# A change to a kernel

A Trainium2 kernel in raw Bass. Each change is traced through the code before it is run; then its result is given, and at the end why.

## The inputs

From the reference program:

~~~python
kernel_name = 'mk_adaln_d1_jaxref_r4_15fa87'
_drawn_inputs = setup_inputs
def setup_inputs(seed: int=0):
    np.random.seed(seed)
    _w = jnp.asarray
    def _L0_attn_setup():
        import jax, jax.numpy as jnp
        import numpy as np
        import math
        B, L, D, H = (32, 128, 1024, 32)
        HD = D // H
        key = jax.random.key(seed)
        ks = jax.random.split(key, 9)
        s = 1.0 / math.sqrt(D)
        return {'x': jax.random.normal(ks[0], (B, L, D), jnp.float32), 'Wq': jax.random.normal(ks[1], (D, D), jnp.float32) * s, 'bq': jax.random.normal(ks[2], (D,), jnp.float32) * s, 'Wk': jax.random.normal(ks[3], (D, D), jnp.float32) * s, 'bk': jax.random.normal(ks[4], (D,), jnp.float32) * s, 'Wv': jax.random.normal(ks[5], (D, D), jnp.float32) * s, 'bv': jax.random.normal(ks[6], (D,), jnp.float32) * s, 'Wo': jax.random.normal(ks[7], (D, D), jnp.float32) * s, 'bo': jax.random.normal(ks[8], (D,), jnp.float32) * s}
    _L0_attn_in = _L0_attn_setup()
    def _L0_ffn_setup():
        import jax, jax.numpy as jnp
        import numpy as np
        LORA_SCALE = 16.0 / jnp.sqrt(16.0)
        TOP_K = 2
        key = jax.random.key(seed)
        k1, k2, k3, k4 = jax.random.split(key, 4)
        B_, S, D, O, E, R = (4, 512, 1024, 1024, 4, 16)
        x = jax.random.normal(k1, (B_, S, D), dtype=jnp.float32)
        router_w = jax.random.normal(k2, (E, D), dtype=jnp.float32) * 0.02
        A = jax.random.normal(k3, (E, R, D), dtype=jnp.float32) * 0.02
        B = jax.random.normal(k4, (O,), dtype=jnp.float32)
        B = jax.random.normal(k4, (E, O, R), dtype=jnp.float32) * 0.02
        return {'x': x, 'router_w': router_w, 'A': A, 'B': B}
    _L0_ffn_in = _L0_ffn_setup()
    _L0_c = _w((lambda *s: np.random.randn(*s).astype(np.float32) * 0.05)(4, 1024))
    _L0_wmod = _w((lambda *s: np.random.randn(*s).astype(np.float32) * 0.05)(1024, 6 * 1024) * 1024 ** (-0.5))
    _d = {'L0_attn_x': _L0_attn_in['x'], 'L0_attn_Wq': _L0_attn_in['Wq'], 'L0_attn_bq': _L0_attn_in['bq'], 'L0_attn_Wk': _L0_attn_in['Wk'], 'L0_attn_bk': _L0_attn_in['bk'], 'L0_attn_Wv': _L0_attn_in['Wv'], 'L0_attn_bv': _L0_attn_in['bv'], 'L0_attn_Wo': _L0_attn_in['Wo'], 'L0_attn_bo': _L0_attn_in['bo'], 'L0_ffn_router_w': _L0_ffn_in['router_w'], 'L0_ffn_A': _L0_ffn_in['A'], 'L0_ffn_B': _L0_ffn_in['B'], 'L0_c': _L0_c, 'L0_wmod': _L0_wmod}
    _x0 = _d['L0_attn_x']
    _d['L0_attn_x'] = jax.random.normal(jax.random.fold_in(jax.random.key(seed), 1), (4, 1024, 1024), dtype=_x0.dtype)
    del _x0
    return _d
def setup_inputs(seed=0):
    import zlib
    import numpy as np
    out = dict(_drawn_inputs(seed))
    spreads = {}
    factors = {'L0_attn_bq': 61.738, 'L0_attn_bk': 64.0, 'L0_attn_bv': 6.779, 'L0_attn_bo': 7.477}
    for name, (base, spread) in spreads.items():
        noise = np.random.default_rng([zlib.crc32(name.encode()), seed]).standard_normal(out[name].shape)
        drawn = base * np.exp(spread * noise) if base else spread * noise
        out[name] = jnp.asarray(drawn.astype(out[name].dtype))
    for name, factor in factors.items():
        out[name] = (out[name] * factor).astype(out[name].dtype)
    return out
~~~

## The kernel

This version passes the check below. Parts that the changes do not touch are left out, as marked.

~~~python
from contextlib import ExitStack
import numpy as np
import concourse.bass as bass
from concourse import mybir
F32 = mybir.dt.float32
F32R = mybir.dt.float32r
BF16 = mybir.dt.bfloat16
ALU = mybir.AluOpType
ACT = mybir.ActivationFunctionType
AX = mybir.AxisListType
P = 128
BANK = 512
# ... lines 13 to 16 left out
def wait_apart(eng, sem, value, tally):
    eng.wait_ge(sem, value)
    eng.sem_inc(tally, 1)
class Chain:
    def __init__(self, eng, sem, tally, base=0):
        self.eng, self.sem, self.tally, self.value = eng, sem, tally, base
    def link(self, ins):
        ins.then_inc(self.sem, 1)
        self.value = self.value + 1
        wait_apart(self.eng, self.sem, self.value, self.tally)
def adaln_block(nc, x, Wq, bq, Wk, bk, Wv, bv, Wo, bo, router_w, lora_a, lora_b, c, wmod, out):
    NB, L, D = x.shape
    KT = D // P
    TT = L // P
    HD = D // HEADS
    HG = P // HD
    E, R, _ = lora_a.shape
    ER = E * R
    NR = ER + E
# ... lines 36 to 40 left out
    assert HD == 32 and L == 1024 and D == 1024
    gate_rows = nc.dram_tensor("gate_rows", [NB, 2, D], F32).ap()
    mod_rows = nc.dram_tensor("mod_rows", [NB, 6 * D], F32).ap()
    w_cols = nc.dram_tensor("w_cols", [3, KT, P, D], F32).ap()
# ... lines 45 to 49 left out
    with ExitStack() as top:
        def keep(name, shape, dt=F32):
            return top.enter_context(nc.sbuf_tensor(name, shape, dt))
        ident = keep("ident", [P, P])
# ... lines 54 to 57 left out
        up_t = keep("up_t", [ER, D])
        tally = top.enter_context(nc.semaphore("tally"))
        with ExitStack() as early:
            xn = early.enter_context(nc.sbuf_tensor("xn", [P, TT, D], F32))
# ... lines 62 to 70 left out
def prepare(nc, s):
    tally = s["tally"]
    (NB, D, KT, NR, ER, E, R, ident, bias_col, mod1_col, silu_c, down_t, up_t, mod_rows) = (
        s[n] for n in "NB D KT NR ER E R ident bias_col mod1_col silu_c down_t up_t mod_rows".split())
    MC = 2 * D // BANK
    CB = NB * KT
    MR = 2 * KT * NB
    with ExitStack() as ctx:
        def sb(name, shape, dt=F32):
            return ctx.enter_context(nc.sbuf_tensor(name, shape, dt))
        def sem(name):
            return ctx.enter_context(nc.semaphore(name))
        c_in = sb("c_in", [CB, P])
        bias_in = sb("bias_in", [3 * KT, P])
        down_in = sb("down_in", [NR, D])
        up_in = sb("up_in", [P, KT, ER])
# ... lines 87 to 102 left out
        def _(sp):
# ... lines 104 to 106 left out
            sp.dma_start(down_in[0:ER, :], s["lora_a"].rearrange("e r d -> (e r) d")).then_inc(small_loaded, 16)
            sp.dma_start(down_in[ER:NR, :], s["router_w"]).then_inc(small_loaded, 16)
            lb = s["lora_b"].rearrange("e (t p) r -> e p t r", p=P)
            for e in range(E):
                sp.dma_start(up_in[:, :, e * R:(e + 1) * R], lb[e]).then_inc(small_loaded, 16)
            for k in range(KT):
                sp.dma_start(wm[:, k], wm_view[:, k, 0:2 * D]).then_inc(wm_loaded[k], 16)
# ... lines 114 to 118 left out
            for b in range(0, NB, 2):
                sp.dma_start(mod1_in[b * 2 * KT:(b + 1) * 2 * KT, :], mod_rows[b, 0:2 * D].rearrange("(r p) -> r p", p=P)).then_inc(mod_loaded, 16)
        @block.gpsimd
        def _(pool):
            nc.gpsimd.memset(ident[:], 0.0).then_inc(ident_ready, 1)
            pool.wait_ge(ident_ready, 1)
            nc.gpsimd.affine_select(out=ident[:], in_=ident[:], compare_op=ALU.not_equal, fill=1.0, base=0,
                                    pattern=[[-1, P]], channel_multiplier=1).then_inc(ident_ready, 1)
        @block.tensor
        def _(pe):
            pe.wait_ge(ident_ready, 2)
            pe.wait_ge(small_loaded, 16 * (6 + E))
            nc.tensor.transpose(ps_small[:, 0:CB], c_in[:], ident[0:CB, 0:CB])
            nc.tensor.transpose(ps_small[:, P:P + 3 * KT], bias_in[:], ident[0:3 * KT, 0:3 * KT]).then_inc(small_done, 1)
            pe.wait_ge(silu_ready, 1)
            for k in range(KT):
                pe.wait_ge(small_copied, k + 1)
                nc.tensor.transpose(ps_small[:, 0:NR], down_in[:, k * P:(k + 1) * P], ident[0:NR, 0:NR])
                nc.tensor.transpose(ps_small[0:ER, P:2 * P], up_in[:, k], ident[:]).then_inc(small_done, 1)
# ... lines 138 to 145 left out
            nc.tensor.transpose(ps_small[:, 0:MR], mod1_in[:], ident[0:MR, 0:MR]).then_inc(small_done, 1)
        @block.scalar
        def _(act):
# ... lines 149 to 154 left out
            for b in range(1, NB, 2):
                act.dma_start(mod1_in[b * 2 * KT:(b + 1) * 2 * KT, :], mod_rows[b, 0:2 * D].rearrange("(r p) -> r p", p=P)).then_inc(mod_loaded, 16)
        @block.vector
        def _(dve):
            chain = Chain(dve, dve_chain, tally)
            dve.wait_ge(silu_exp, 1)
            chain.link(nc.vector.tensor_scalar_add(silu_e[:], silu_e[:], 1.0))
            chain.link(nc.vector.reciprocal(silu_r[:], silu_e[:]))
            nc.vector.tensor_tensor(silu_c[:].rearrange("p k b -> p b k"), ps_small[:, 0:CB].rearrange("p (b k) -> p b k", b=NB),
                                    silu_r[:].rearrange("p (b k) -> p b k", b=NB), ALU.mult).then_inc(silu_ready, 1)
            chain.link(nc.vector.tensor_copy(bias_col[:], ps_small[:, P:P + 3 * KT]))
            dve.sem_inc(small_copied, 1)
            for k in range(KT):
                dve.wait_ge(small_done, k + 2)
                chain.link(nc.vector.tensor_copy(down_t[:, k], ps_small[:, 0:NR]))
                nc.vector.tensor_copy(up_t[:, k * P:(k + 1) * P], ps_small[0:ER, P:2 * P]).then_inc(small_copied, 1)
# ... lines 171 to 177 left out
            chain.link(nc.vector.tensor_copy(col[:, :, 0], src[:, :, 0]))
            chain.link(nc.vector.tensor_scalar_add(col[:, :, 1], src[:, :, 1], 1.0))
def project(nc, s):
    tally = s["tally"]
    (xn, x_loaded, load_x, NB, L, D, KT, TT, QC, NG, ident, bias_col, mod1_col, silu_c, mod_rows, w_cols, qk_split, v_tok) = (
        s[n] for n in "xn x_loaded load_x NB L D KT TT QC NG ident bias_col mod1_col silu_c mod_rows w_cols qk_split v_tok".split())
# ... lines 184 to 186 left out
    with ExitStack() as ctx:
        def sb(name, shape, dt=F32):
            return ctx.enter_context(nc.sbuf_tensor(name, shape, dt))
        def sem(name):
            return ctx.enter_context(nc.semaphore(name))
# ... lines 192 to 201 left out
        w_nat = sb("w_nat", [P, 3, D])
# ... lines 203 to 217 left out
        MOD0 = 2 * D
        assert 6 * D - MOD0 == KT * BANK
# ... lines 220 to 253 left out
        def _(sp):
            def keep(n, m):
                wait_apart(sp, w_copied, 3 * n + m + 1, tally)
# ... lines 257 to 263 left out
            def batch(b, first=False, last=False):
                if not last:
                    wait_apart(sp, h_turned, NH * (b + 1), tally)
# ... lines 267 to 269 left out
                def group(g, part):
                    n = b * KT + g
                    def refill(m):
                        if first and part < 2:
                            keep(n + 1, m)
                        if first and part == 0:
                            wait_apart(sp, w_turned, 3 * (n + 1) + m + 1, tally)
                            load_natural(sp, m, g + 2)
                        else:
# ... lines 279 to 282 left out
                            wait_apart(sp, w_lo_done, 3 * (n + 1) + m + 1, tally)
                            load_weights(sp, m, (g + 2) % KT)
                    wait_apart(sp, v_copied, QC * (n + 2), tally)
# ... lines 286 to 295 left out
                    if last and part < 2:
                        wait_apart(sp, mod_done, g + 1, tally)
# ... lines 298 to 312 left out
        def _(pool):
# ... lines 314 to 318 left out
            def batch(b, first=False, last=False):
                for i in range(NH):
# ... lines 321 to 323 left out
                    nc.gpsimd.tensor_tensor(h_lo[:, k, cols], h_full[:, i % 3], h_hi[:, k, cols].bitcast(F32), ALU.subtract).then_inc(h_lo_done, 1)
# ... lines 325 to 331 left out
            def weights_lo(n, m):
                pool.wait_ge(w_hi_done, 3 * n + m + 1)
                nc.gpsimd.tensor_tensor(w_lo[:, m], w_raw[:, m], w_hi[:, m].bitcast(F32), ALU.subtract).then_inc(w_lo_done, 1)
# ... lines 335 to 343 left out
        def _(act):
# ... lines 345 to 347 left out
            def split_hi(n, g, u):
# ... lines 349 to 351 left out
                wait_apart(act, unit_done, UNITS * n + u + 1, tally)
# ... lines 353 to 399 left out
        def _(dve):
# ... lines 401 to 403 left out
            def layernorm(tile, t):
                chain = Chain(dve, dve_chain, tally, (tile - TT) * 3)
                src = xn[:, t]
                for i in range(2):
                    last = nc.vector.bn_stats(stats[:, i], src[:, i * (D // 2):(i + 1) * (D // 2)])
                    chain.link(last)
                chain.link(nc.vector.bn_aggr(mean_var[:], stats[:].rearrange("p a b -> p (a b)")))
                nc.vector.tensor_scalar_add(mean_var[:, 1:2], mean_var[:, 1:2], EPS).then_inc(var_ready, 1)
                dve.wait_ge(rstd_ready, tile + 1)
                nc.vector.tensor_scalar(src, src, mean_var[:, 0:1], rstd[:], ALU.subtract, ALU.mult).then_inc(xn_ready, 1)
            def batch(b, first=False, last=False):
                cols = mod1_col[:].rearrange("p (b v k) -> p b v k", b=NB, v=2)
                for i in range(NH):
# ... lines 417 to 419 left out
                    nc.vector.tensor_scalar(h_full[:, i % 3], ps_h[i % 2][:], cols[:, b, 1, k:k + 1], cols[:, b, 0, k:k + 1],
                                            ALU.mult, ALU.add).then_inc(h_full_done, 1)
                with dve.Fori(0, KT) as g:
                    n = b * KT + g
                    for u in range(UNITS):
                        if last and u == UNITS - 1:
                            wait_apart(dve, mod_done, g + 1, tally)
# ... lines 427 to 435 left out
                        else:
                            dve.wait_ge(hi_done, (UNITS - QC) * n + u - QC + 1)
                            part = slice(ch * BANK, (ch + 1) * BANK)
                            nc.vector.scalar_tensor_tensor(qk_lo[:, m - 1, part], ps_u[u % 2][:], bias, qk_hi[:, m - 1, part].bitcast(F32),
                                                           ALU.add, ALU.subtract).then_inc(unit_free, 1)
# ... lines 441 to 445 left out
            for i in range(QC):
                dve.wait_ge(x_loaded[i], 16)
                for t in range(i * half, (i + 1) * half):
                    for p in range(2):
                        nc.vector.bn_stats(first_stats[:, t, p], xn[:, t, p * (D // 2):(p + 1) * (D // 2)]).then_inc(first_chain, 1)
# ... lines 451 to 456 left out
            for i in range(QC):
                dve.wait_ge(rstd_ready, (i + 1) * half)
                for t in range(i * half, (i + 1) * half):
                    nc.vector.tensor_scalar(xn[:, t], xn[:, t], first_mv[:, t, 0:1], first_rstd[:, t:t + 1], ALU.subtract, ALU.mult).then_inc(xn_ready, 1)
            batches(dve, batch)
        @block.tensor
        def _(pe):
            def turn_w(n, m):
# ... lines 465 to 467 left out
                for k in range(KT):
                    last = nc.tensor.transpose(ps_w[:, k], w_nat[:, m, k * P:(k + 1) * P], ident[:])
# ... lines 470 to 472 left out
            def batch(b, first=False, last=False):
                for i in range(NH):
# ... lines 475 to 478 left out
                    for t in range(BANK // P):
                        done = nc.tensor.transpose(ps_h[i % 2][:, t * P:(t + 1) * P], xn[:, half * (BANK // P) + t, k * P:(k + 1) * P], ident[:])
                    done.then_inc(h_turned, 1)
                def group(g, part):
                    n = b * KT + g
                    turn = first and part == 0
                    def unit(u):
# ... lines 486 to 488 left out
                        if m == 0:
                            wait_apart(pe, h_lo_done, NH * b + KT * (ch + 1) + 3, tally)
# ... lines 491 to 496 left out
                    def turn_v(ch):
                        pe.wait_ge(unit_free, UNITS * n + ch + 1 + 2)
                        pe.wait_ge(v_copied, QC * n + ch + 1)
                        for t in range(BANK // P):
                            last = nc.tensor.transpose(ps_v[ch][:, t * P:(t + 1) * P], v_feat[:, ch, t * P:(t + 1) * P], ident[:])
# ... lines 502 to 509 left out
                    if last:
                        pe.wait_ge(wm_loaded, 16 * (g + 1))
                        wait_apart(pe, rows_ready, SEG * g + SEG, tally)
# ... lines 513 to 527 left out
def attend(nc, s):
    tally = s["tally"]
    (L, KT, TT, HD, HG, QC, NG, SCALE, QK_ROWS, SHIFT_ROW, ident, qk_split, v_tok, att_raw, att_sum) = (
        s[n] for n in "L KT TT HD HG QC NG SCALE QK_ROWS SHIFT_ROW ident qk_split v_tok att_raw att_sum".split())
# ... lines 532 to 547 left out
        one = [(1, u) for u in range(HALF, NROW)] if not (last and i + 1 >= SLOTS) else []
        two = [(2, u) for u in range(HALF)] if not (last and i + 2 >= SLOTS) else []
# ... lines 550 to 552 left out
    with ExitStack() as ctx:
        def sb(name, shape, dt=F32):
            return ctx.enter_context(nc.sbuf_tensor(name, shape, dt))
        def sem(name):
            return ctx.enter_context(nc.semaphore(name))
# ... lines 558 to 592 left out
        def _(sp):
# ... lines 594 to 606 left out
            def group(tb, i, last):
# ... lines 608 to 614 left out
                for n, k in enumerate(ends):
                    ch = steps[k][0]
                    cols = slice(ch * BANK, (ch + 1) * BANK)
                    wait_apart(sp, out_free, 2 * (QC * t + n + 1) + 2, tally)
# ... lines 619 to 624 left out
        def _(pool):
            nc.gpsimd.memset(mask_b[:], 0.0).then_inc(pool_const, 1)
            nc.gpsimd.tensor_copy(ident_b[:], ident[:]).then_inc(mask_ready, 1)
# ... lines 628 to 636 left out
            def group(tb, i, last):
                t = tb * SLOTS + i
                def add(k, h, heads):
                    if h == 0:
                        wait_apart(pool, score_free, 2 * NSTEP * t + 2 * (k + 1) + 2, tally)
# ... lines 642 to 646 left out
                def mask(k):
                    ch, j = steps[k]
                    wait_apart(pool, score_free, 2 * NSTEP * t + 2 * (k + 1) + 2, tally)
# ... lines 650 to 689 left out
        def _(dve):
# ... lines 691 to 702 left out
            def max_shift(before, bank):
                dve.wait_ge(row_done, before + 1)
                nc.vector.tensor_scalar(shift[:], bank[0:HG * TT, 0:P], -1.0, None, ALU.mult).then_inc(row_free, 1)
# ... lines 706 to 724 left out
        def _(pe):
# ... lines 726 to 740 left out
            def turn_max(t, before, bank, banks=2):
                pe.wait_ge(max_ready, t + 1)
                pe.wait_ge(row_free, before - banks + 1 + 2)
                nc.tensor.transpose(bank[0:HG * TT, 0:P], row_max[:], ident[:]).then_inc(row_done, 1)
# ... lines 745 to 795 left out
                        if u == NROW:
                            turn_max(t + 1, order(t, p), bank)
                        else:
                            slot = (i + ahead) % SLOTS
                            if ahead == 2 and u == 0:
                                pe.wait_ge(qkv_loaded[slot], 16 * 7 * (tb + 1 + (i + 2) // SLOTS))
                            row(slot, u, order(t, p), bank)
                pe.wait_ge(shift_loaded[i], 16 * (tb + 1))
                for k in range(NSTEP):
                    scores(t, i, k, 0)
                    pass_1()
                    if k > 0:
                        weigh(t, i, k - 1)
                    pass_1()
                    scores(t, i, k, 1)
                    pass_1()
                    if k > 0:
                        add_up(t, k - 1)
                    pass_1()
                while todo:
                    pass_1()
                weigh(t, i, NSTEP - 1)
                add_up(t, NSTEP - 1)
                pe.wait_ge(prob_free, NSTEP * (t + 1) + PBUF)
                pe.sem_inc(slot_free, 1)
            groups(pe, group)
def finish(nc, s):
    tally = s["tally"]
    (x, out, bo, NB, L, D, KT, E, R, ER, NR, ident, down_t, up_t, mod_rows, gate_rows, Wo, att_raw, att_sum, att_inv, HD, HG) = (
        s[n] for n in "x out bo NB L D KT E R ER NR ident down_t up_t mod_rows gate_rows Wo att_raw att_sum att_inv HD HG".split())
    T = 2
    CW = T * P
    CPB = L // CW
    NC = NB * CPB
    HV = D // BANK
    UN = T * HV
    KP = BANK // CW
    TG = KT // KP
    TB = TG - 1
    with ExitStack() as ctx:
        def sb(name, shape, dt=F32):
            return ctx.enter_context(nc.sbuf_tensor(name, shape, dt))
        def sem(name):
            return ctx.enter_context(nc.semaphore(name))
        wo_hi = sb("wo_hi", [P, KT, D], F32R)
        wo_lo = sb("wo_lo", [P, KT, D], F32R)
        at_hi = [sb(f"at_hi{i}", [P, KT, CW], F32R) for i in range(2)]
        at_lo = [sb(f"at_lo{i}", [P, KT, CW], F32R) for i in range(2)]
        res = [sb(f"res{i}", [P, T, D]) for i in range(2)]
        at_raw = sb("at_raw", [P, KT, CW])
        at_inv = sb("at_inv", [P, KT, CW])
        mod2_in = sb("mod2_in", [2 * KT * NB, P])
        mod2_col = sb("mod2_col", [P, NB * 2 * KT])
        gate_in = sb("gate_in", [2 * KT * NB, P])
        sign = sb("sign", [2 * KT * NB, P])
        mag = sb("mag", [2 * KT * NB, P])
        inv = sb("inv", [P, NB, HEADS * L // P])
        gates_bc = sb("gates_bc", [P, 2, 2, D])
        bo_bc = sb("bo_bc", [P, D])
        att_y = sb("att_y", [P, UN, BANK])
        xn = sb("xn4", [P, T, D])
        h2t = sb("h2t", [P, KT, CW])
        delta = sb("delta", [P, T, D])
        stats = sb("stats4", [P, 2, 6])
        mean_var = sb("mean_var4", [P, T, 2])
        rstd = sb("rstd4", [P, T])
        minus_half = sb("minus_half4", [P, 1])
        lower = sb("lower", [P, E, E])
        down = sb("down", [P, T, NR])
        top1 = sb("top1", [P, T])
        above = sb("above", [P, T, E, E])
        equal = sb("equal", [P, T, E, E])
        rank = sb("rank", [P, T, E])
        logit = sb("logit", [P, T, E])
        expo = sb("expo", [P, T, E])
        kept = sb("kept", [P, T, E])
# ... lines 872 to 878 stand in the diff
        ps_d2 = ctx.enter_context(nc.psum_tensor("ps_d", [P, 2, BANK], F32))
        ps_y, ps_d = [ps_y2[:, i] for i in range(2)], [ps_d2[:, i] for i in range(2)]
        wo_in = [xn[:, 0], xn[:, 1], delta[:, 0], delta[:, 1]]
        wo_in += [att_y[:, i * HV:(i + 1) * HV].rearrange("p a b -> p (a b)") for i in range(T)]
        wo_in += [h2t[:, i * KT // T:(i + 1) * KT // T].rearrange("p k c -> p (k c)") for i in range(T)]
        ps_wo = [ps.rearrange("p a (k n) -> p (a k) n", n=P) for ps in (ps_y2[:], ps_d2[:])]
        assert len(wo_in) == KT
        wo_loaded = [sem(f"wo_loaded{t}") for t in range(KT)]
        wo_turned, wo_hi_done, wo_lo_done = sem("wo_turned"), sem("wo_hi_done"), sem("wo_lo_done")
        bc_loaded, gates_loaded, const_ready = sem("bc_loaded"), sem("gates_loaded"), sem("const_ready4")
        mod_loaded, mod_turned, mod_ready = sem("mod_loaded4"), sem("mod_turned"), sem("mod_ready")
        gate_loaded, gate_ready, gate_stored = sem("gate_loaded"), sem("gate_ready"), sem("gate_stored")
        at_loaded, at_divided = sem("at_loaded"), sem("at_divided")
        at_hi_done, at_lo_done = sem("at_hi_done"), sem("at_lo_done")
        sums_loaded, inv_ready, inv_stored = sem("sums_loaded"), sem("inv_ready"), sem("inv_stored")
        res_loaded = [sem(f"res_loaded{i}") for i in range(2)]
        y_done, y_free, x1_ready = sem("y_done"), sem("y_free"), sem("x1_ready")
        dve_chain, start_chain, var_ready, rstd_ready, xn_ready = sem("dve_chain4"), sem("start_chain"), sem("var_ready4"), sem("rstd_ready4"), sem("xn_ready4")
# ... lines 897 to 902 stand in the diff
            with eng.Fori(0, NB - 1) as b:
                for i in range(CPB):
                    body(b, i, False)
            for i in range(CPB):
                body(NB - 1, i, True)
        def tokens(a, b, i):
            return a[b + i // CPB, (i % CPB) * CW:(i % CPB + 1) * CW, :].rearrange("(t p) d -> p t d", p=P)
        @block.sync
        def _(sp):
            def load_raw(b, i):
                cols = slice((i % CPB) * CW, (i % CPB + 1) * CW)
                sp.dma_start(at_raw[:], att_raw[b + i // CPB].rearrange("g p n -> p g n")[:, :, cols]).then_inc(at_loaded, 16)
            def load_inv(b, i):
                cols = slice((i % CPB) * CW, (i % CPB + 1) * CW)
                for h in range(HG):
                    src = att_inv[b + i // CPB, :, h, cols].unsqueeze(0).to_broadcast([HD, KT, CW])
                    sp.dma_start(at_inv[h * HD:(h + 1) * HD], src).then_inc(at_loaded, 16)
            def load_at(b, i):
                load_raw(b, i)
                load_inv(b, i)
            def load_res(b, i):
                sp.dma_start(res[i % 2][:], tokens(x, b, i)).then_inc(res_loaded[i % 2], 16)
            def load_gates(b):
                src = gate_rows[bass.ds(b, 1)].to_broadcast([P, 2, D])
                sp.dma_start(gates_bc[:, :, b % 2], src).then_inc(gates_loaded, 16)
            def by_partition(a, b):
                return a[b].rearrange("g h n -> (g h n)").rearrange("(p n) -> p n", p=P)
            def load_wo(t):
                sp.dma_start(wo_in[t], Wo[t * P:(t + 1) * P, :]).then_inc(wo_loaded[t], 16)
            sp.dma_start(inv[:, 0], by_partition(att_sum, 0)).then_inc(sums_loaded, 16)
            for t in range(KT // 2):
                load_wo(t)
            load_raw(0, 0)
            sp.wait_ge(inv_ready, 1)
            sp.dma_start(by_partition(att_inv, 0), inv[:, 0]).then_inc(inv_stored, 16)
            load_wo(KT // 2)
            sp.wait_ge(inv_stored, 16)
            load_inv(0, 0)
            for t in range(KT // 2 + 1, KT):
                load_wo(t)
            for b in range(NB):
                rows = slice(b * 2 * KT, (b + 1) * 2 * KT)
                sp.dma_start(mod2_in[rows, :], mod_rows[b, 3 * D:5 * D].rearrange("(r p) -> r p", p=P)).then_inc(mod_loaded, 16)
                for i, v in enumerate((2, 5)):
                    rows = slice((b * 2 + i) * KT, (b * 2 + i + 1) * KT)
# ... lines 948 to 953 stand in the diff
            sp.dma_start(gate_rows.rearrange("b v (r p) -> (b v r) p", p=P), gate_in[:]).then_inc(gate_stored, 16)
            sp.wait_ge(at_lo_done, 1)
            load_at(0, 1)
            sp.wait_ge(gate_stored, 16)
            load_gates(0)
            sp.wait_ge(inv_ready, 2)
            for b in range(1, NB):
                sp.dma_start(by_partition(att_inv, b), inv[:, b]).then_inc(inv_stored, 16)
            sp.wait_ge(inv_stored, 16 * NB)
            sp.wait_ge(gates_loaded, 16)
            load_gates(1)
            load_res(0, 1)
            sp.wait_ge(at_lo_done, 2)
            load_at(0, 2)
            def chunk(b, i, last):
                n = b * CPB + i
                if not (last and i + 3 >= CPB):
                    wait_apart(sp, at_lo_done, n + 3, tally)
                    load_at(b, i + 3)
                wait_apart(sp, out_ready, T * (n + 1), tally)
                sp.dma_start(tokens(out, b, i), delta[:]).then_inc(out_stored, 16)
                if not (last and i + 2 >= CPB):
                    load_res(b, i + 2)
                if i == CPB - 1 and not last:
                    wait_apart(sp, gates_loaded, 16 * (b + 2), tally)
                    load_gates((b + 2) % NB)
            chunks(sp, chunk)
            sp.wait_ge(gates_loaded, 16 * (NB + 1))
            sp.wait_ge(out_stored, 16 * (NC + 1))
        @block.gpsimd
        def _(pool):
            nc.gpsimd.memset(minus_half[:], -0.5).then_inc(const_ready, 1)
            nc.gpsimd.memset(lower[:], 1.0).then_inc(const_ready, 1)
# ... lines 987 to 992 stand in the diff
            def rsqrt(b, i, a):
                pool.wait_ge(var_ready, T * (b * CPB + i) + a + 1)
                nc.gpsimd.tensor_tensor(rstd[:, a:a + 1], mean_var[:, a, 1:2], minus_half[:], ALU.pow).then_inc(rstd_ready, 1)
            for i in range(2):
                split_lo(0, i)
            for a in range(T):
                rsqrt(0, 0, a)
            def chunk(b, i, last):
                n = b * CPB + i
                if not (last and i + 2 >= CPB):
                    split_lo(b, i + 2)
                for a in range(T):
                    if not (last and i == CPB - 1):
                        rsqrt(b, i + 1, a)
                    pool.wait_ge(d_free, UN * n + HV * (a + 1) + 2)
                    nc.gpsimd.tensor_tensor(delta[:, a], delta[:, a], res[i % 2][:, a], ALU.add).then_inc(out_ready, 1)
            chunks(pool, chunk)
# ... lines 1010 to 1015 stand in the diff
                if not first:
                    act.wait_ge(y_done, UN * (n - 1))
                act.wait_ge(at_divided, n + 1)
                nc.scalar.copy(at_hi[i % 2][:], at_raw[:]).then_inc(at_hi_done, 1)
            for i in range(T):
                for t in range(i * KT // T, (i + 1) * KT // T):
                    act.wait_ge(wo_turned, t + 1)
                    nc.scalar.copy(wo_hi[:, :, t * P:(t + 1) * P], ps_wo[t % 2]).then_inc(wo_hi_done, 1)
                split_hi(0, i, first=True)
            act.wait_ge(mod_ready, 2)
            def chunk(b, i, last):
                n = b * CPB + i
                for q in range(TG):
                    if q == 0:
                        act.wait_ge(down_done, n + 1)
                    wait_apart(act, turned, TG * n + q + 1, tally)
                    for j in range(KP):
                        k = q * KP + j
                        nc.scalar.activation(h2t[:, k], ps_t[q % TB][:, j * CW:(j + 1) * CW], ACT.Identity,
                                             bias=cols[:, b, 0, k:k + 1], scale=cols[:, b, 1, k:k + 1]).then_inc(h2_ready, 1)
                if not (last and i + 2 >= CPB):
                    split_hi(b, i + 2)
                act.wait_ge(logit_ready, n + 1)
                nc.scalar.activation(expo[:], logit[:], ACT.Exp).then_inc(exp_ready, 1)
            chunks(act, chunk)
        @block.vector
        def _(dve):
            dve.sem_inc(wo_lo_done, 2)
            dve.sem_inc(y_free, 2)
            dve.sem_inc(d_free, 2)
            dve.sem_inc(mid_t_ready, 1)
            dve.sem_inc(out_stored, 16)
            def divide(b, i):
                dve.wait_ge(at_loaded, 16 * (1 + HG) * (b * CPB + i + 1))
                nc.vector.tensor_tensor(at_raw[:], at_raw[:], at_inv[:], ALU.mult).then_inc(at_divided, 1)
            def residual(b, i, u, chain):
                n = b * CPB + i
                bb = b + i // CPB
                a, hv = divmod(u, HV)
                cols = slice(hv * BANK, (hv + 1) * BANK)
                y = att_y[:, u]
                if u == 0:
                    dve.wait_ge(gates_loaded, 16 * (bb + 1))
                dve.wait_ge(y_done, UN * n + u + 1)
                nc.vector.tensor_tensor(y, ps_y[u % 2], bo_bc[:, cols], ALU.add).then_inc(y_free, 1)
                wait_apart(dve, y_free, UN * n + u + 1 + 2, tally)
                chain.link(nc.vector.tensor_tensor(y, y, gates_bc[:, 0, bb % 2, cols], ALU.mult))
                if u == 0:
                    dve.wait_ge(res_loaded[i % 2], 16 * (b * (CPB // 2) + i // 2 + 1))
                nc.vector.tensor_tensor(res[i % 2][:, a, cols], res[i % 2][:, a, cols], y, ALU.add).then_inc(x1_ready, 1)
            def layernorm(b, i, a, chain):
                n = b * CPB + i
                r = res[i % 2]
                dve.wait_ge(x1_ready, UN * n + HV * (a + 1))
                for hv in range(2):
                    chain.link(nc.vector.bn_stats(stats[:, hv], r[:, a, hv * (D // 2):(hv + 1) * (D // 2)]))
                chain.link(nc.vector.bn_aggr(mean_var[:, a], stats[:].rearrange("p a b -> p (a b)")))
                nc.vector.tensor_scalar_add(mean_var[:, a, 1:2], mean_var[:, a, 1:2], EPS).then_inc(var_ready, 1)
                dve.wait_ge(rstd_ready, T * n + a + 1)
                nc.vector.tensor_scalar(xn[:, a], r[:, a], mean_var[:, a, 0:1], rstd[:, a:a + 1], ALU.subtract, ALU.mult).then_inc(xn_ready, 1)
            def gates(n, chain):
                dve.wait_ge(down_done, n + 2)
                chain.link(nc.vector.tensor_copy(down[:], ps_l[:, 0:T * NR].rearrange("p (t r) -> p t r", t=T)))
                lg = down[:, :, ER:NR]
                own = lg.unsqueeze(3).to_broadcast([P, T, E, E])
                other = lg.unsqueeze(2).to_broadcast([P, T, E, E])
                chain.link(nc.vector.reduce_max(top1[:], lg, AX.X))
                nc.vector.tensor_tensor(logit[:], lg, top1[:].unsqueeze(2).to_broadcast([P, T, E]), ALU.subtract).then_inc(logit_ready, 1)
                chain.link(nc.vector.tensor_tensor(above[:], other, own, ALU.is_gt))
                chain.link(nc.vector.tensor_tensor(equal[:], other, own, ALU.is_equal))
                chain.link(nc.vector.tensor_tensor(equal[:], equal[:], lower[:].unsqueeze(1).to_broadcast([P, T, E, E]), ALU.mult))
                chain.link(nc.vector.tensor_tensor(above[:], above[:], equal[:], ALU.add))
                chain.link(nc.vector.reduce_sum(rank[:], above[:], AX.X))
                dve.wait_ge(exp_ready, n + 1)
                chain.link(nc.vector.scalar_tensor_tensor(kept[:], rank[:], 2.0, expo[:], ALU.is_lt, ALU.mult))
# ... lines 1091 to 1098 stand in the diff
                    a, hv = divmod(u, HV)
                    cols = slice(hv * BANK, (hv + 1) * BANK)
                    if u == 0:
                        dve.wait_ge(gates_loaded, 16 * (b + 1))
                        dve.wait_ge(out_stored, 16 * (n + 1))
                    wait_apart(dve, d_done, UN * n + u + 1, tally)
                    nc.vector.tensor_tensor(delta[:, a, cols], ps_d[u % 2], gates_bc[:, 1, b % 2, cols], ALU.mult).then_inc(d_free, 1)
            def modulation():
                start = Chain(dve, start_chain, tally)
                dve.wait_ge(gate_loaded, 16 * 2 * NB)
                start.link(nc.vector.tensor_scalar(sign[:], gate_in[:], 0.0, 2.0, ALU.is_ge, ALU.mult))
                start.link(nc.vector.tensor_scalar(mag[:], gate_in[:], -1.0, None, ALU.mult))
                start.link(nc.vector.tensor_tensor(mag[:], gate_in[:], mag[:], ALU.max))
                start.link(nc.vector.tensor_scalar(mag[:], mag[:], 0.25, None, ALU.max))
                nc.vector.scalar_tensor_tensor(gate_in[:], sign[:], -1.0, mag[:], ALU.add, ALU.mult).then_inc(gate_ready, 1)
            dve.wait_ge(sums_loaded, 16)
            nc.vector.reciprocal(inv[:, 0], inv[:, 0]).then_inc(inv_ready, 1)
            for i in range(T):
                for t in range(i * KT // T, (i + 1) * KT // T):
                    dve.wait_ge(wo_hi_done, t + 1)
                    nc.vector.tensor_tensor(wo_lo[:, :, t * P:(t + 1) * P], ps_wo[t % 2], wo_hi[:, :, t * P:(t + 1) * P].bitcast(F32),
                                            ALU.subtract).then_inc(wo_lo_done, 1)
                if i > 0:
                    dve.wait_ge(sums_loaded, 16 * NB)
                    nc.vector.reciprocal(inv[:, 1:], inv[:, 1:]).then_inc(inv_ready, 1)
                divide(0, i)
                if i == 0:
                    modulation()
            dve.wait_ge(mod_turned, 1)
            src = ps_l[:, 0:2 * KT * NB].rearrange("p (b v k) -> p b v k", b=NB, v=2)
            col = mod2_col[:].rearrange("p (b v k) -> p b v k", b=NB, v=2)
            nc.vector.tensor_copy(col[:, :, 0], src[:, :, 0]).then_inc(mod_ready, 1)
            nc.vector.tensor_scalar_add(col[:, :, 1], src[:, :, 1], 1.0).then_inc(mod_ready, 1)
            dve.wait_ge(bc_loaded, 16)
            dve.wait_ge(const_ready, 3)
            chain = Chain(dve, dve_chain, tally)
            for u in range(UN):
                residual(0, 0, u, chain)
# ... lines 1137 to 1143 stand in the diff
                chain = Chain(dve, dve_chain, tally, n * (PRO + GATES) + PRO)
                if not (last and i + 2 >= CPB):
                    divide(b, i + 2)
                if ahead:
                    residual(b, i + 1, 0, chain)
                gates(n, chain)
# ... lines 1150 to 1156 stand in the diff
                experts(b, i, range(2))
                if ahead:
                    residual(b, i + 1, 3, chain)
                    layernorm(b, i + 1, 1, chain)
                experts(b, i, range(2, UN))
            chunks(dve, chunk)
        @block.tensor
        def _(pe):
            pe.sem_inc(down_done, 1)
            def project(b, i, u):
                n = b * CPB + i
                a, hv = divmod(u, HV)
                if u == 0:
                    pe.wait_ge(at_lo_done, n + 1)
                pe.wait_ge(y_free, UN * n + u + 1)
                tok, cols = slice(a * P, (a + 1) * P), slice(hv * BANK, (hv + 1) * BANK)
                for g in range(KT):
                    for j, (h, w) in enumerate(((at_hi, wo_hi), (at_lo, wo_hi), (at_hi, wo_lo))):
                        last = nc.tensor.matmul(ps_y[u % 2], h[i % 2][:, g, tok], w[:, g, cols], start=g == 0 and j == 0, stop=g == KT - 1 and j == 2)
                last.then_inc(y_done, 1)
            def turn(n):
                pe.wait_ge(xn_ready, T * (n + 1))
                for q in range(TG):
                    if q % TB == 0:
                        pe.wait_ge(h2_ready, KT * n + (q // TB + 1) * KP)
                    for j in range(KP):
                        for a in range(T):
                            k = q * KP + j
                            last = nc.tensor.transpose(ps_t[q % TB][:, j * CW + a * P:j * CW + (a + 1) * P], xn[:, a, k * P:(k + 1) * P], ident[:])
                    last.then_inc(turned, 1)
            def go_down(n):
                pe.wait_ge(h2_ready, KT * (n + 1) + KP)
                pe.wait_ge(mid_t_ready, n + 1)
                for a in range(T):
                    for k in range(KT):
# ... lines 1192 to 1207 stand in the diff
                for k in range(KT):
# ... lines 1209 to 1214 stand in the diff
            for u in range(1, UN):
                project(0, 0, u)
            def chunk(b, i, last):
                n = b * CPB + i
                ahead = not (last and i == CPB - 1)
                for u, other in enumerate((turn, go_down, turn_mid, go_up)):
                    if ahead:
                        project(b, i + 1, u)
                    other(n)
            chunks(pe, chunk)
_INS = ["L0_attn_x", "L0_attn_Wq", "L0_attn_bq", "L0_attn_Wk", "L0_attn_bk", "L0_attn_Wv", "L0_attn_bv", "L0_attn_Wo",
        "L0_attn_bo", "L0_ffn_router_w", "L0_ffn_A", "L0_ffn_B", "L0_c", "L0_wmod"]
def kernel(**inputs):
    import concourse.bacc as _bacc
    from concourse.bass_utils import run_bass_kernel_spmd as _run
    nc = _bacc.Bacc("TRN2", target_bir_lowering=False, num_devices=1)
    arrays, args = {}, []
    for name in _INS:
        a = np.ascontiguousarray(inputs[name])
        arrays[f"in_{name}"] = a
        args.append(nc.dram_tensor(f"in_{name}", a.shape, mybir.dt.from_np(a.dtype), kind="ExternalInput").ap())
    out = nc.dram_tensor("out_x", arrays["in_L0_attn_x"].shape, F32, kind="ExternalOutput").ap()
    adaln_block(nc, *args, out)
    r = _run(nc, [arrays], core_ids=[0])
    return r.results[0]["out_x"]
~~~

## The check

Each version is built for the chip and then run in the instruction-level simulator with its race detector on. The run must end, and the outputs must be finite and agree with the reference within bounds. A version can fail by a data race, a semaphore race, a deadlock, NaN or inf, wrong values, a read of memory that it has not written, or a refusal by the build. The simulator fills memory that was never written with NaN and refuses most reads of bytes that still belong to an earlier tile.

## Change 1, to the kernel above

~~~diff
--- before.py
+++ after.py
@@ -872,7 +872,11 @@
         denom = sb("denom", [P, T])
         gate = sb("gate", [P, T, E])
         mid = sb("mid", [P, T, ER])
-        mid_t = sb("mid_t", [ER, CW])
+        mid_hi = sb("mid_hi", [P, T, ER], F32R)
+        mid_split = sb("mid_split", [P, T, 2, ER])
+        mid_t = sb("mid_t", [2 * ER, CW], F32R)
+        up_hi = sb("up_hi", [2 * ER, D], F32R)
+        up_lo = sb("up_lo", [2 * ER, D], F32R)
         ps_y2 = ctx.enter_context(nc.psum_tensor("ps_y", [P, 2, BANK], F32))
         ps_t = [ctx.enter_context(nc.psum_tensor(f"ps_t{i}", [P, BANK], F32)) for i in range(TB)]
         ps_l = ctx.enter_context(nc.psum_tensor("ps_l", [P, BANK], F32))
@@ -897,6 +901,7 @@
         turned, h2_ready, down_done = sem("turned"), sem("h2_ready"), sem("down_done")
         logit_ready, exp_ready, mid_ready = sem("logit_ready"), sem("exp_ready"), sem("mid_ready")
         mid_turned, mid_t_ready = sem("mid_turned"), sem("mid_t_ready")
+        up_hi_done, up_copied, up_lo_done = sem("up_hi_done"), sem("up_copied"), sem("up_lo_done")
         d_done, d_free, out_ready, out_stored = sem("d_done"), sem("d_free"), sem("out_ready"), sem("out_stored")
         block = ctx.enter_context(nc.Block())
         def chunks(eng, body):
@@ -948,6 +953,8 @@
                     sp.dma_start(gate_in[rows, :], mod_rows[b, v * D:(v + 1) * D].rearrange("(r p) -> r p", p=P)).then_inc(gate_loaded, 16)
             for b in range(1, NB):
                 sp.dma_start(inv[:, b], by_partition(att_sum, b)).then_inc(sums_loaded, 16)
+            sp.wait_ge(up_hi_done, 1)
+            sp.dma_start(up_hi[ER:2 * ER, :].bitcast(F32), up_hi[0:ER, :].bitcast(F32)).then_inc(up_copied, 16)
             sp.dma_start(bo_bc[:], bo.rearrange("(o d) -> o d", o=1).to_broadcast([P, D])).then_inc(bc_loaded, 16)
             load_res(0, 0)
             sp.wait_ge(gate_ready, 1)
@@ -987,6 +994,9 @@
             pool.wait_ge(const_ready, 2)
             nc.gpsimd.affine_select(out=lower[:], in_=lower[:], compare_op=ALU.is_gt, fill=0.0, base=0,
                                     pattern=[[1, E], [-1, E]], channel_multiplier=0).then_inc(const_ready, 1)
+            nc.gpsimd.memset(up_lo[ER:2 * ER, :].bitcast(F32), 0.0).then_inc(up_lo_done, 1)
+            pool.wait_ge(up_hi_done, 1)
+            nc.gpsimd.tensor_tensor(up_lo[0:ER, :], up_t[:], up_hi[0:ER, :].bitcast(F32), ALU.subtract).then_inc(up_lo_done, 1)
             def split_lo(b, i):
                 pool.wait_ge(at_hi_done, b * CPB + i + 1)
                 nc.gpsimd.tensor_tensor(at_lo[i % 2][:], at_raw[:], at_hi[i % 2][:].bitcast(F32), ALU.subtract).then_inc(at_lo_done, 1)
@@ -1010,6 +1020,7 @@
         @block.scalar
         def _(act):
             act.sem_inc(h2_ready, KP)
+            nc.scalar.copy(up_hi[0:ER, :], up_t[:]).then_inc(up_hi_done, 1)
             cols = mod2_col[:].rearrange("p (b v k) -> p b v k", b=NB, v=2)
             def split_hi(b, i, first=False):
                 n = b * CPB + i
@@ -1091,8 +1102,11 @@
                 chain.link(nc.vector.reduce_sum(denom[:], kept[:], AX.X))
                 chain.link(nc.vector.reciprocal(denom[:], denom[:]))
                 chain.link(nc.vector.scalar_tensor_tensor(gate[:], kept[:], LORA_SCALE, denom[:].unsqueeze(2).to_broadcast([P, T, E]), ALU.mult, ALU.mult))
-                nc.vector.tensor_tensor(mid[:].rearrange("p t (e r) -> p t e r", e=E), down[:, :, 0:ER].rearrange("p t (e r) -> p t e r", e=E),
-                                        gate[:].unsqueeze(3).to_broadcast([P, T, E, R]), ALU.mult).then_inc(mid_ready, 1)
+                chain.link(nc.vector.tensor_tensor(mid[:].rearrange("p t (e r) -> p t e r", e=E), down[:, :, 0:ER].rearrange("p t (e r) -> p t e r", e=E),
+                                                   gate[:].unsqueeze(3).to_broadcast([P, T, E, R]), ALU.mult))
+                chain.link(nc.vector.tensor_copy(mid_hi[:], mid[:]))
+                nc.vector.tensor_copy(mid_split[:, :, 0], mid_hi[:].bitcast(F32)).then_inc(mid_ready, 1)
+                nc.vector.tensor_tensor(mid_split[:, :, 1], mid[:], mid_hi[:].bitcast(F32), ALU.subtract).then_inc(mid_ready, 1)
             def experts(b, i, units):
                 n = b * CPB + i
                 for u in units:
@@ -1137,7 +1151,7 @@
             for a in range(T):
                 layernorm(0, 0, a, chain)
             PRO = UN + 3 * T
-            GATES = 11
+            GATES = 13
             def chunk(b, i, last):
                 n = b * CPB + i
                 ahead = not (last and i == CPB - 1)
@@ -1150,7 +1164,7 @@
                 if ahead:
                     residual(b, i + 1, 1, chain)
                 dve.wait_ge(mid_turned, n + 1)
-                nc.vector.tensor_copy(mid_t[:], ps_l[0:ER, CW:CW + CW]).then_inc(mid_t_ready, 1)
+                nc.vector.tensor_copy(mid_t[:], ps_l[:, CW:CW + CW]).then_inc(mid_t_ready, 1)
                 if ahead:
                     residual(b, i + 1, 2, chain)
                     layernorm(b, i + 1, 0, chain)
@@ -1192,16 +1206,17 @@
                         last = nc.tensor.matmul(ps_l[:, a * NR:(a + 1) * NR], h2t[:, k, a * P:(a + 1) * P], down_t[:, k], start=k == 0, stop=k == KT - 1)
                 last.then_inc(down_done, 1)
             def turn_mid(n):
-                wait_apart(pe, mid_ready, n + 1, tally)
+                wait_apart(pe, mid_ready, 2 * (n + 1), tally)
                 for a in range(T):
-                    last = nc.tensor.transpose(ps_l[0:ER, CW + a * P:CW + (a + 1) * P], mid[:, a], ident[:])
+                    last = nc.tensor.transpose(ps_l[:, CW + a * P:CW + (a + 1) * P], mid_split[:, a].rearrange("p s r -> p (s r)"), ident[:])
                 last.then_inc(mid_turned, 1)
             def go_up(n):
                 pe.wait_ge(mid_t_ready, n + 2)
                 for u in range(UN):
                     a, hv = divmod(u, HV)
                     pe.wait_ge(d_free, UN * n + u + 1)
-                    nc.tensor.matmul(ps_d[u % 2], mid_t[:, a * P:(a + 1) * P], up_t[:, hv * BANK:(hv + 1) * BANK], start=True, stop=True).then_inc(d_done, 1)
+                    nc.tensor.matmul(ps_d[u % 2], mid_t[:, a * P:(a + 1) * P], up_hi[:, hv * BANK:(hv + 1) * BANK], start=True, stop=False)
+                    nc.tensor.matmul(ps_d[u % 2], mid_t[:, a * P:(a + 1) * P], up_lo[:, hv * BANK:(hv + 1) * BANK], start=False, stop=True).then_inc(d_done, 1)
             for t in range(KT):
                 pe.wait_ge(wo_loaded[t], 16)
                 pe.wait_ge(wo_lo_done, t + 1)
@@ -1209,6 +1224,8 @@
                     last = nc.tensor.transpose(ps_wo[t % 2][:, k], wo_in[t][:, k * P:(k + 1) * P], ident[:])
                 last.then_inc(wo_turned, 1)
             pe.wait_ge(wo_lo_done, KT + 2)
+            pe.wait_ge(up_copied, 16)
+            pe.wait_ge(up_lo_done, 2)
             project(0, 0, 0)
             pe.wait_ge(mod_loaded, 16 * NB)
             nc.tensor.transpose(ps_l[:, 0:2 * KT * NB], mod2_in[:], ident[0:2 * KT * NB, 0:2 * KT * NB]).then_inc(mod_turned, 1)
~~~

### Trace

1. The hunks, in order.
- 872: adds `mid_hi` (F32R), `mid_split`, `up_hi`, `up_lo` (F32R); `mid_t` grows to [2*ER, CW], F32R.
- 897: semaphores `up_hi_done`, `up_copied`, `up_lo_done`.
- 948: SP waits `up_hi_done`, then copies `up_hi[0:ER]` to `up_hi[ER:2*ER]` by DMA, `up_copied` +16.
- 987: Pool zeroes the upper half of `up_lo` and writes the remainder into the lower half; `up_lo_done` +1 each.
- 1010: ACT copies `up_t` into `up_hi[0:ER]`.
- 1091: `gates` gains two chain links; `mid_ready` gets two increments per chunk.
- 1137: `GATES` 11 to 13.
- 1150: the `mid_t` copy reads all partitions of `ps_l`.
- 1192: `turn_mid` waits `2 * (n + 1)` and transposes `mid_split`; `go_up` issues two matmuls per unit.
- 1209: PE waits `up_copied` 16 and `up_lo_done` 2.

2. Numbers. E = 4, R = 16, ER = 64, 2*ER = 128 partitions, NR = 68, T = 2, CW = 256, CPB = 4, NC = 16, HV = 2, UN = 4, KT = 8, PRO = 4 + 6 = 10.

3. SBUF space. Does the growth fit? Bytes per partition in `finish`: `wo_hi`, `wo_lo` 65536; `at_hi`, `at_lo` 4 x 8192 = 32768; `res` 16384; `at_raw`, `at_inv` 16384; `mod2_in`, `gate_in`, `sign`, `mag` 2048; `mod2_col` 256; `inv` 4 x 256 x 4 = 4096; `gates_bc` 16384; `bo_bc` 4096; `att_y`, `xn`, `h2t`, `delta` 32768; `down` 544; `mid` 512; `mid_t` 1024; small tiles under 700. That is about 193500. New: `mid_hi` 512, `mid_split` 1024, `up_hi` and `up_lo` 8192, together 9728; `mid_t` keeps 1024 per partition. Kept at top level: `ident` 512, `up_t` 4096, `down_t` 8 x 68 x 4 = 2176 as it is indexed, and `bias_col`, `mod1_col`, `silu_c` about 480 by their use. Total about 210500. The Trainium skill, "SBUF — State Buffer", gives about 208 KiB usable, 212992 bytes. The declarations on lines 54 to 57 are left out, as is the alignment of tensors. On the printed sizes about 2.4 KiB stay free: tight, but inside.

4. Chain count. Does 13 match the links? In `gates`: `down` copy, `reduce_max`, `is_gt`, `is_equal`, mult, add, `rank`, `kept`, `denom` sum, reciprocal, `gate` make 11, the old constant. The `mid` product and the `mid_hi` copy add two: 13. A chunk runs four `residual` links and two `layernorm` calls of three, 10, plus 13. Chunk 0 starts at base 10 and ends at 33; chunk 1's base is 1 x 23 + 10 = 33. Chunk 7 starts at 171. Chunk 15 starts at 355, is not `ahead`, and ends at 368. The bases meet.

5. Read after write inside DVE. `mid` is linked before `tensor_copy(mid_hi[:], mid[:])`, and that copy is linked before the two `mid_split` instructions. Those two write disjoint slices, `[:, :, 0]` and `[:, :, 1]`, and only read `mid` and `mid_hi`. Next chunk's writes of `mid` and `mid_hi` follow `dve.wait_ge(mid_turned, n + 1)`, which PE raises only after `mid_ready` reaches 2(n+1), so both readers have completed. Both inputs of the subtract start at partition 0.

6. `mid_ready`. PE waits 2, 16, 32 for n = 0, 7, 15. Can a later chunk's increment meet the wait? Chunk n+1's increments are issued after DVE passes `mid_turned >= n + 1`, which follows PE's wait. The value 2(n+1) therefore means both halves of chunk n. The same wait keeps the next writes of `mid_split` behind the transposes that read it: `mid_turned` rides on the last transpose, and the Trainium skill, "PSUM — Partial Sum Buffer", states that matmuls start and complete in program order.

7. `ps_l`. The transposes take [128, 128] from `mid_split[:, a]` and fill columns 256 to 383 and 384 to 511 on all 128 partitions, inside one bank. The copy `ps_l[:, CW:CW + CW]` reads exactly these, shape [128, 256] as `mid_t`. Bank sharing: the DVE `down` copy is linked before `mid_ready` rises; `go_down(n+1)` waits `mid_t_ready >= n + 2`, reached with the seed of 1 by the `mid_t` copy of chunk n. Partitions 64 to 127 are covered by the same two waits.

8. `mid_t` reuse. Does the copy in chunk n+1 overrun the matmuls of `go_up(n)`? It waits `mid_turned >= n + 2`, which sits on a transpose issued after those matmuls; DVE has also passed `d_done >= UN * n + 4` in `experts`, now attached to the second matmul of each pair.

9. `up_hi`, `up_lo`. `up_t` is written in `prepare`, a previous block, and was read in `finish` before. ACT writes partitions 0 to 63 with `up_hi_done` on the copy; SP and Pool both wait for 1, the only increment. The DMA writes partitions 64 to 127; Pool reads only 0 to 63. The memset covers 64 to 127 of `up_lo`, the subtract 0 to 63: disjoint. PE's waits for 16 and 2 are full totals and precede the first `go_up`. Every byte of both tensors has a writer.

10. Operand legality. The DMA has both sides bitcast to F32, so no cast is asked of the SP queue, which the Trainium skill, "DMA: Bandwidth & Descriptors", reserves for GpSimd. Pool touches SBUF only, its memset starting at partition 64. The matmul has K = 128, M = 128, N = 512, both operands F32R. Two F32R tensors are partly written through an F32 view; whether the builder objects, the Trainium skill does not say. The values are zeros and bit copies of already rounded data.

11. Cycle? ACT's copy is its first engine instruction and waits on nothing, so `up_hi_done` always rises. SP's wait comes after all `wo` and first `at` loads. Pool's wait comes before `split_lo`, with no dependence back on PE. Each new wait is reachable.

12. Values. Rows 0 to 63 of `mid_t` hold hi, rows 64 to 127 lo. First matmul, `start=True`: hi x up_hi + lo x up_hi. Second, accumulating in the same bank: hi x up_lo + lo x 0. Only lo x lo is dropped, and lo is rounded once more, both second-order. The two `ps_d` halves are separate banks, so the groups do not clear each other's bits.

13. Weighing. No certain fault follows from the printed lines. Possible ones, in the order met: a build refusal over the narrow SBUF margin or the F32 views of F32R tensors. The riskiest new access is PE's read of `mid_split`, closed by `wait_apart(pe, mid_ready, 2 * (n + 1), tally)`, with the chain held in step by `GATES = 13`. The version is expected to pass.

Verdict before the run: it passes the check (chance of passing: 72 in 100).

### Result

The version failed with a data race.

~~~text
RaceCondition: Serialization hazard (Pool instruction with Q7 core 4 writing SBUF partitions 64-79 then Pool instruction with Q7 core 0 writing SBUF partitions 64-79): the earlier instruction is Pool instruction #622 and engine Pool is only synchronized with Pool instructions through #621 when the current instruction issues; two Q7 cores both reading, or both writing, the same 16 SBUF partitions at the same time can corrupt data and hang the Pool engine (seen on trn2 hardware). Make the Pool engine wait for the earlier instruction's completion before it issues the current one.
Earlier instruction:
I-9723 :  PL TensorScalarAffineSelect wait:S[const_ready4]>=2 out=[dt.float32@lower_set:[[16, 128], [1, 16]]] in=[R[Pool_zero], dt.float32@lower_set:[[16, 128], [1, 16]]] base=0 pattern=[[1, 4], [-1, 4]] channel_multiplier=0 compare_op=AluOpType.is_gt fill_value=nan  update:S[const_ready4]++1
Current instruction:
I-9724 :  PL Memset out=[dt.float32@up_lo_set+65536:[[1024, 64], [1, 1024]]] mode=Const constant=0  update:S[up_lo_done]++1
~~~

## Trying a fix

The message pairs Pool instruction #622, the `affine_select` on `lower` (I-9723), with the new memset of `up_lo[ER:2 * ER]` (I-9724). Pool is synchronized only through #621. Cores count from the operand's start partition: `lower` starts at 0, so core 4 writes 64-79; the memset starts at 64, so core 0 writes 64-79. The only wait, `const_ready` 2, covers the two earlier memsets. The change set this off by putting the shifted memset directly behind. Pool must wait for `const_ready` 3 first. The same slip follows the memset: the subtract touches 0-63, but `split_lo` writes all 128 partitions, with core 4 on 64-79, and `at_hi_done` does not cover the memset. A wait for `up_lo_done` 1 before the subtract, while only the memset can have raised it, closes that side.

~~~diff
--- before.py
+++ after.py
@@ -995,5 +995,7 @@
             nc.gpsimd.affine_select(out=lower[:], in_=lower[:], compare_op=ALU.is_gt, fill=0.0, base=0,
                                     pattern=[[1, E], [-1, E]], channel_multiplier=0).then_inc(const_ready, 1)
+            pool.wait_ge(const_ready, 3)
             nc.gpsimd.memset(up_lo[ER:2 * ER, :].bitcast(F32), 0.0).then_inc(up_lo_done, 1)
+            pool.wait_ge(up_lo_done, 1)
             pool.wait_ge(up_hi_done, 1)
             nc.gpsimd.tensor_tensor(up_lo[0:ER, :], up_t[:], up_hi[0:ER, :].bitcast(F32), ALU.subtract).then_inc(up_lo_done, 1)
~~~

Both neighbours of the shifted memset are now separated from it by completion waits. `const_ready` reaches 3 from Pool's own three instructions, and `up_lo_done` reaches 1 from the memset alone, its second increment being issued after the wait. Neither can deadlock, and no count or space total changes. What remains is a second fault that the early stop hid, in the F32R split, the doubled `mid_ready` or the values; the recounted chains make that unlikely. Chance of passing: 87 in 100.

The patched version passed the check.

The run confirms that the two waits suffice together; neither was tried alone, so the one after the memset rests on reading the code, and the patched version was not run on a chip. The patch cures the fault and keeps the whole change. It gives up the overlap of the select with the memset and of the memset with the subtract. No other printed Pool instruction in `finish` starts at a partition other than 0.

## Why change 1 failed

The deciding rule comes from the message: two Q7 cores must not both read, or both write, the same 16 partitions unsynchronized, even in different tensors. The Trainium skill, "GPSIMD Engine Reference", agrees that consecutive Pool instructions are no barrier between cores.

Before the change, `split_lo` followed the select and also started at partition 0, so each core kept its own partitions. The message reports that the hazard can corrupt data and hang the engine, seen on trn2.

The trace in hindsight. Step 10 held the fact and passed over it: "Pool touches SBUF only, its memset starting at partition 64." It checked memory legality only. Step 9 compared the memset with the instruction after it ("disjoint"), by bytes of `up_lo`. Neither looked at the instruction before it. Step 13's "No certain fault follows from the printed lines" was therefore false: the select, the memset and the single wait for `const_ready` 2 are all printed.

What called for the question was a start at partition 64 directly behind a select that starts at 0: which core serves the shared partitions in each?

The counts of steps 3, 4 and 6 recount correctly. Step 13's two possible faults, the SBUF margin and the F32 views, both stand in the patched version, which built. Step 13 also named PE's read of `mid_split` the riskiest new access; that read stands unchanged in the patched version, and the fault lay at the memset.

To carry over. When a change places GpSimd instructions whose operands start at different partitions near each other, count the cores from each operand's start. Where two different cores would both read, or both write, the same 16 partitions, in any tensor, look for a completion wait between the two instructions.
